# A change to a kernel

A Trainium2 kernel in raw Bass. Each change is traced through the code before it is run; then its result is given, and at the end why.

## The inputs

From the reference program:

~~~python
kernel_name = 'mk_seq_postln_d2_jaxref_r8_e5ca85'
~~~

The reference program's inputs, by name, type and shape:

~~~text
L0_attn_x: float32 [4, 512, 256]
L0_ffn_w_up_q: int32 [1024, 256]
L0_ffn_w_up_scale: float32 [1024, 4]
L0_ffn_b_up: float32 [1024]
L0_ffn_w_up_lora_a: float32 [256, 16]
L0_ffn_w_up_lora_b: float32 [16, 1024]
L0_ffn_w_down_q: int32 [256, 1024]
L0_ffn_w_down_scale: float32 [256, 16]
L0_ffn_b_down: float32 [256]
L0_ffn_w_down_lora_a: float32 [1024, 16]
L0_ffn_w_down_lora_b: float32 [16, 256]
L1_attn_W_key: float32 [64, 256]
L1_attn_W_value: float32 [64, 256]
L1_attn_W_output: float32 [256, 64]
L1_attn_W_shift: float32 [256, 256]
L1_attn_gate: float32 [256]
L1_attn_time_decay: float32 [64]
L1_attn_time_first: float32 [64]
L1_attn_ln_gamma: float32 [256]
L1_attn_ln_beta: float32 [256]
L1_ffn_gate_w: float32 [256, 8]
L1_ffn_w1: float32 [8, 256, 128]
L1_ffn_b1: float32 [8, 128]
L1_ffn_w2: float32 [8, 128, 256]
L1_ffn_b2: float32 [8, 256]
L1_ffn_shared_w1: float32 [256, 256]
L1_ffn_shared_b1: float32 [256]
L1_ffn_shared_w2: float32 [256, 256]
L1_ffn_shared_b2: float32 [256]
~~~

## The kernel

This version passes the check below. Parts that the changes do not touch are left out, as marked.

~~~python
from contextlib import ExitStack
import concourse.bass as bass
from concourse import mybir
F32 = mybir.dt.float32
F32R = mybir.dt.float32r
I32 = mybir.dt.int32
ALU = mybir.AluOpType
ACT = mybir.ActivationFunctionType
AX = mybir.AxisListType
P = 128
EPS = 1e-5
BLOCK = 64
RING = 3
FILLER = -3.0e38
TAKEN = 3.0e38
LN_SUMS, LN_STATS, LN_AGGR, LN_DONE = 2, 6, 10, 14
def post_ln_kernel(nc, x, up_q, up_scale, b_up, up_a, up_b, dn_q, dn_scale, b_down, dn_a, dn_b,
                   w_key, w_value, w_output, w_shift, gate, time_decay, time_first, ln_gamma,
                   ln_beta, gate_w, w1, b1, w2, b2, sw1, sb1, sw2, sb2, out):
    B, T, D = x.shape
    H = up_q.shape[0]
    R = up_a.shape[1]
    S = w_key.shape[0]
    E = gate_w.shape[1]
    DT, TT, HT = D // P, T // P, H // P
    SHT = sw1.shape[1] // P
    NU = E + SHT
    assert (D, T, S, E, w1.shape[2], B) == (256, 512, 64, 8, P, 4)
    with ExitStack() as ctx:
        def sb(name, shape, dt=F32):
            return ctx.enter_context(nc.sbuf_tensor(name, shape, dt))
        def pair(name, shape):
            return sb(name + "_hi", shape, F32R), sb(name + "_lo", shape, F32R)
        def sem(name):
            return ctx.enter_context(nc.semaphore(name))
        def f32(ap):
            return ap.bitcast(F32)
        bank = {n: ctx.enter_context(nc.psum_tensor(n, [P, 512], F32))
                for n in ("T0", "T1", "U0", "U1", "D0", "D1", "M0", "M1")}
        Tb = [bank["T0"], bank["T1"]]
        Ub = [bank["U0"], bank["U1"]]
        Db = [bank["D0"], bank["D1"]]
        Mb = [bank["M0"], bank["M1"]]
        def tok(banks, t):
            return banks[t // 2][:, (t % 2) * D:(t % 2 + 1) * D]
        ident = sb("ident", [P, P])
        up_hl = pair("up_w", [P, DT, H])
        dn_hl = pair("dn_w", [P, HT, D])
# ... lines 49 to 53 left out
        w2_hl = pair("w2_w", [P, E, D])
        sw1_hl = pair("sw1_w", [P, DT, SHT * P])
        sw2_hl = pair("sw2_w", [P, SHT, D])
        b2_hl = pair("b2_rows", [P, D])
        bup_c = sb("bup_c", [P, HT])
# ... lines 59 to 66 left out
        def view(buf, at, *shape):
            n = shape[0] * (shape[1] if len(shape) > 1 else 1) * (shape[2] if len(shape) > 2 else 1)
            ap = buf[:, at:at + n]
            if len(shape) == 2:
                return ap.rearrange("p (a b) -> p a b", a=shape[0])
            if len(shape) == 3:
                return ap.rearrange("p (a b c) -> p a b c", a=shape[0], b=shape[1])
            return ap
        w1r = view(stage_moe, 0, E, DT, P)
        w2r = view(stage_moe, E * D, E, D)
        GB = 4
# ... lines 78 to 84 left out
        x2 = view(stage_q, 0, TT, D)
        x1 = view(stage_q, TT * D, TT, D)
# ... lines 87 to 95 left out
        rbuf = [r_01[:, 0, :], r_01[:, 1, :], view(stage_lora, 2 * H, T)]
# ... lines 97 to 102 left out
        obuf = sb("obuf", [P, TT, D])
# ... lines 104 to 119 left out
        xin = sb("xin", [P, TT, D])
# ... lines 121 to 134 left out
        x3 = [x3_0, x1]
# ... lines 136 to 138 left out
        marked = sb("marked", [P, TT, 2 * E])
        chosen = sb("chosen", [P, TT, E])
        gexp = sb("gexp", [P, TT, E])
        gsum = sb("gsum", [P, TT])
        gates = sb("gates", [P, TT, E])
        gates_hi = sb("gates_hi", [P, TT, E], F32R)
        gAT_r = sb("gAT_r", [P, T], F32R)
        r_hi = [sb(f"r_hi{i}", [P, T], F32R) for i in range(RING)]
        r_lo = [sb(f"r_lo{i}", [P, T], F32R) for i in range(RING)]
        ysum = sb("ysum", [P, TT, D])
        stats = sb("stats", [P, TT, 6])
        mv = {n: sb(f"mv{n}", [P, TT, 2]) for n in range(1, 6)}
        veps = sb("veps", [P, TT])
        rstd = {n: sb(f"rstd{n}", [P, TT]) for n in range(1, 6)}
        ld_x = sem("ld_x")
        ld_up = sem("ld_up")
        ld_dn = sem("ld_dn")
        ld_l1 = sem("ld_l1")
        ld_bc = sem("ld_bc")
        ld_moe = sem("ld_moe")
        saved = sem("saved")
# ... lines 160 to 178 left out
        t_lo = {n: sem(f"lo_{n}") for n in t_ps}
        ln = {n: sem(f"ln{n}") for n in range(1, 6)}
# ... lines 181 to 192 left out
        hid_r = sem("hid_r")
        hid_hi = sem("hid_hi")
# ... lines 195 to 206 left out
        gT_ps = sem("gT_ps")
        gT_sb = sem("gT_sb")
        g_bc = sem("g_bc")
        mhid_ps = sem("mhid_ps")
        mhid_r = sem("mhid_r")
# ... lines 212 to 215 left out
        LN_OF = {1: (attn_ps, Mb), 2: (ffn_ps, Db), 3: (shift_ps, Mb), 4: (out_ps, Mb),
                 5: (moe_ps, Db)}
        N_GATE, N_SOFT, N_KV = 21, 5, 3
        L0 = [("x_split",), ("xT",), ("energy",), ("softmax",), ("PT",), ("attn",),
              ("ln_stats", 1), ("ln_apply", 1), ("x1T",)]
        L1 = [("x2T",), ("shift",), ("ln_stats", 3), ("ln_apply", 3), ("zT",), ("kv",), ("wkv",),
              ("outp",), ("ln_stats", 4), ("ln_apply", 4), ("x3T",), ("logits",), ("gating",),
              ("gT",)]
        def units(b, up, down, n, before=(), after=()):
            res = [(up, b, k) for k in range(LAG)] + list(before)
            for k in range(n):
                res += ([(up, b, k + LAG)] if k + LAG < n else []) + [(down, b, k)]
            return res
        LAG = 2
        def dense(f, m):
            res = units(f, "up", "down", HT) if f is not None else []
            if m is not None:
                rest = units(m, "eup", "edown", NU, before=[("gbias", m)])
                if f is not None:
                    res = res[:-2] + [rest[0], res[-2], rest[1], res[-1], ("ln_stats", f, 2), ("ln_apply", f, 2)]
                    rest = rest[LAG:]
                res += rest + [("ln_stats", m, 5), ("ln_apply", m, 5)]
            else:
                res += [("ln_stats", f, 2), ("ln_apply", f, 2)]
            return res
        def of(b, steps):
            return [(s[0], b, *s[1:]) for s in steps]
        def woven(main, side, at):
            res = []
            for i, s in enumerate(main):
                res.append(s)
                res += [side[n] for n, a in enumerate(at) if a == i]
            return res
        PLAN = {
            "start": [("x_split", 0), ("xT", 0), ("energy", 0), ("fold_up", 0), ("softmax", 0), ("PT", 0),
                      ("attn", 0), ("ln_stats", 0, 1), ("fold_down", 0), ("ln_apply", 0, 1), ("x1T", 0),
                      ("fold_l1", 0)],
            "first": [0, 1, 3, 4, 5, 7, 9, 11, 16],
            "L1": [0, 1, 2, 3, 4, 5, 6, 7, 8, 9, 10, 11, 12, 13],
            "L0": [20, 21, 24, 25, 27, 30, 32, 33, 39],
            "L1_last": [19, 20, 22, 23, 24, 26, 27, 29, 30, 31, 33, 34, 35, 37],
            "moe": 12,
        }
        PROLOGUE = PLAN["start"] + woven(dense(0, None), of(1, L0), PLAN["first"])
        PROLOGUE.insert(len(PLAN["start"]) + PLAN["moe"], ("fold_moe", 0))
        def middle(i):
            return woven(dense(i + 1, i), of(i, L1) + of(i + 2, L0), PLAN["L1"] + PLAN["L0"])
        LAST = (woven(dense(B - 1, B - 2), of(B - 2, L1) + of(B - 1, L1), PLAN["L1"] + PLAN["L1_last"])
                + dense(None, B - 1))
        def slot(b):
            return 1 if isinstance(b, int) and b == B - 1 else 0
        def run(eng, ops):
            for s in PROLOGUE:
                if s[0] in ops:
                    ops[s[0]](*s[1:])
            for i in range(B - 2):
                for s in middle(i):
                    if s[0] in ops:
                        ops[s[0]](*s[1:])
            for s in LAST:
                if s[0] in ops:
                    ops[s[0]](*s[1:])
        block = ctx.enter_context(nc.Block())
        @block.sync
        def _(sp):
            def load_x(b):
                sp.dma_start(xin[:], x[b].rearrange("(t p) d -> p t d", p=P)).then_inc(ld_x, 16)
            load_x(0)
            sp.dma_start(upq, up_q.rearrange("(k p) d -> p k d", p=P)).then_inc(ld_up, 16)
            sp.dma_start(ups[:], up_scale.rearrange("(k p) c -> p k c", p=P)).then_inc(ld_up, 16)
            sp.wait_ge(zeroed, 1)
            sp.dma_start(upa[:, :, 0:R], up_a.rearrange("(t p) r -> p t r", p=P)).then_inc(ld_up, 16)
            sp.dma_start(upb[0:R, :], up_b).then_inc(ld_up, 16)
            sp.dma_start(bup_c[:], b_up.rearrange("(k p) -> p k", p=P),
                         allow_slow_non_contiguous=True).then_inc(ld_up, 16)
            sp.dma_start(dnq, dn_q.rearrange("(t p) h -> p t h", p=P)).then_inc(ld_dn, 16)
            sp.dma_start(dns[:], dn_scale.rearrange("(t p) c -> p t c", p=P)).then_inc(ld_dn, 16)
            sp.dma_start(dna[:, :, 0:R], dn_a.rearrange("(k p) r -> p k r", p=P)).then_inc(ld_dn, 16)
            sp.dma_start(dnb[0:R, :], dn_b).then_inc(ld_dn, 16)
            sp.dma_start(w1r, w1.rearrange("e (t p) h -> p e t h", p=P)).then_inc(ld_moe, 16)
            sp.dma_start(w2r, w2.rearrange("e p d -> p e d")).then_inc(ld_moe, 16)
            sp.dma_start(sw1r, sw1.rearrange("(t p) h -> p t h", p=P)).then_inc(ld_moe, 16)
            sp.dma_start(sw2r, sw2.rearrange("(t p) d -> p t d", p=P)).then_inc(ld_moe, 16)
            sp.dma_start(b2r[1:1 + E, :], b2).then_inc(ld_moe, 16)
            sp.dma_start(b2r[1 + E:1 + 2 * E, :], b2).then_inc(ld_moe, 16)
            sp.dma_start(b2r[1 + 2 * E:2 + 2 * E, :], sb2.rearrange("(a d) -> a d", a=1)).then_inc(ld_moe, 16)
            sp.dma_start(b1_c[:, 0:E], b1.rearrange("e p -> p e"),
                         allow_slow_non_contiguous=True).then_inc(ld_moe, 16)
            sp.dma_start(b1_c[:, E:NU], sb1.rearrange("(k p) -> p k", p=P),
                         allow_slow_non_contiguous=True).then_inc(ld_moe, 16)
            sp.dma_start(gwr[:], gate_w.rearrange("(t p) e -> p t e", p=P)).then_inc(ld_moe, 16)
            sp.wait_ge(ln[1], LN_SUMS)
            load_x(1)
            def save(b):
                sp.wait_ge(ln[5], b * LN_DONE + LN_DONE)
                sp.dma_start(out[b].rearrange("(t p) d -> p t d", p=P), obuf[:]).then_inc(saved, 16)
            for i in range(B - 2):
                sp.wait_ge(ln[1], (i + 1) * LN_DONE + LN_SUMS)
                sp.dma_start(xin[:], x.rearrange("b (t p) d -> b p t d", p=P)[bass.ds(i + 2, 1)].rearrange("a p t d -> (a p) t d")).then_inc(ld_x, 16)
                sp.wait_ge(ln[5], i * LN_DONE + LN_DONE)
                sp.dma_start(out.rearrange("b (t p) d -> b p t d", p=P)[bass.ds(i, 1)].rearrange("a p t d -> (a p) t d"), obuf[:]).then_inc(saved, 16)
            for b in (B - 2, B - 1):
                save(b)
            sp.wait_ge(saved, 16 * (B + 1))
        @block.gpsimd
        def _(pool):
            g = nc.gpsimd
            g.memset(ident[:], 0.0).then_inc(id_ready, 1)
            pool.wait_ge(id_ready, 1)
            g.affine_select(out=ident[:], in_=ident[:], compare_op=ALU.not_equal, fill=1.0, base=0,
                            pattern=[[-1, P]], channel_multiplier=1).then_inc(id_ready, 1)
            for zero in (upa, upb, dna, dnb, b2r[:]):
# ... lines 328 to 331 left out
            def x_split(b):
                pool.wait_ge(ld_x, b * 16 + 16)
                if not (isinstance(b, int) and b < 2):
                    pool.wait_ge(shift_ps, (b - 2) * 2 + 2)
                g.tensor_copy(x_hl[0][:], xin[:]).then_inc(x_parts, 1)
                pool.wait_ge(x_parts, b * 2 + 1)
                g.tensor_tensor(x_hl[1][:], xin[:], f32(x_hl[0][:]), ALU.subtract).then_inc(x_parts, 1)
            def ln_stats(b, n):
                if n == 1:
                    pool.wait_ge(const_ready, 3)
                pool.wait_ge(ln[n], b * LN_DONE + LN_AGGR)
                g.tensor_scalar(veps[:], mv[n][:, :, 1], EPS, None, ALU.add).then_inc(ln_eps[n], 1)
                pool.wait_ge(ln_eps[n], b + 1)
                g.tensor_tensor(rstd[n][:], veps[:], mhalf[:], ALU.pow).then_inc(ln_r[n], 1)
            def bias_row(b):
                pool.wait_ge(ld_bc, 16 * 5)
                if isinstance(b, int) and b == 0:
                    pool.wait_ge(dn_lo, 4)
                else:
                    pool.wait_ge(ln[2], (b - 1) * LN_DONE + LN_SUMS)
                pool.wait_ge(ln[1], b * LN_DONE + LN_DONE)
                for t in range(TT):
                    op = g.tensor_tensor(x1res[:, t, :], x1[:, t, :], bdown_bc[:], ALU.add)
                    op.then_inc(res1, 1)
            def keep_row(b):
                pool.wait_ge(fold_a, 3)
                pool.wait_ge(fold_v, 8)
                pool.wait_ge(ln[2], b * LN_DONE + LN_DONE)
                for t in range(TT):
                    g.tensor_tensor(x2keep[:, t, :], x2[:, t, :], keep_bc[:], ALU.mult).then_inc(keep2, 1)
            def fold_moe(_):
                pool.wait_ge(ld_moe, 16 * 10)
                parts = [(gw_hl, gwr), (b2_hl, b2r), (w1_hl, w1r), (w2_hl, w2r), (sw1_hl, sw1r),
                         (sw2_hl, sw2r)]
                for n, (hl, raw) in enumerate(parts):
                    g.tensor_copy(hl[0][:], raw[:]).then_inc(wsplit, 1)
                    pool.wait_ge(wsplit, 2 * n + 1)
                    g.tensor_tensor(hl[1][:], raw[:], f32(hl[0][:]), ALU.subtract).then_inc(wsplit, 1)
            def fold_l1(_):
                pool.wait_ge(l1_ps, 2)
                g.memset(gA[:], 0.0).then_inc(const_ready, 1)
                pool.wait_ge(const_ready, 4)
                g.memset(gA[:, :, 1 + 2 * E:2 + 2 * E], 1.0).then_inc(const_ready, 1)
                g.memset(gB[:], 0.0).then_inc(const_ready, 1)
            def gT(b):
                pool.wait_ge(gT_sb, b * 3 + 1)
                for e in range(GB):
                    g.drain()
                    g.partition_broadcast(gbc[:, e, :], gAT[32 * e:32 * e + 1, :],
                                          channels=P).then_inc(g_bc, 1)
                g.drain()
            def eup(b, k):
                if k + GB < E:
                    pool.wait_ge(gT_sb, b * 3 + 2)
                    pool.wait_ge(mhid_g, b * E + k + 1)
                    g.drain()
                    g.partition_broadcast(gbc[:, k, :], gBT[32 * k:32 * k + 1, :],
                                          channels=P).then_inc(g_bc, 1)
                    g.drain()
            def ln_apply(b, n):
                if n == 1:
                    bias_row(b)
                if n == 2:
                    keep_row(b)
# ... lines 396 to 398 left out
        def _(act):
            a = nc.scalar
            for dst, src in ((bdown_bc, b_down), (gate_bc, gate), (gamma_bc, ln_gamma),
                             (beta_bc, ln_beta)):
                act.dma_start(dst[:], src.rearrange("(a d) -> a d", a=1).to_broadcast((P, D))).then_inc(ld_bc, 16)
            act.dma_start(gate_c[:, 0:DT], gate.rearrange("(t p) -> p t", p=P),
                          allow_slow_non_contiguous=True).then_inc(ld_bc, 16)
# ... lines 406 to 412 left out
            def turned(name, hl, b):
                for t in range(DT):
                    act.wait_ge(t_ps[name], b * DT + t + 1)
                    a.activation(hl[0][:, t, :], Tb[t][:], ACT.Copy).then_inc(t_hi[name], 1)
            def softmax(b):
                act.wait_ge(soft_v, b * N_SOFT + 2)
                for i in range(DT):
                    a.activation(prob[:, i, :], Mb[0][:, i * D:(i + 1) * D], ACT.Exp, bias=nmx[:, i:i + 1],
                                 accum_out=esum[:, i:i + 1]).then_inc(soft_e, 1)
            def PT(b):
                act.wait_ge(PT_ps, b + 1)
                a.activation(PT_hl[0][:].rearrange("p t d -> p (t d)"), Mb[1][:], ACT.Copy).then_inc(PT_hi, 1)
            def fold_up(_):
                act.wait_ge(lora_t, 1)
                a.activation(upaT[:], Db[1][:, 0:D], ACT.Copy).then_inc(lora_sb, 1)
                for i in range(2):
                    act.wait_ge(lora_t, 2 + i)
                    a.activation(dnaT[:, i * 512:(i + 1) * 512], Ub[i][:], ACT.Copy).then_inc(lora_sb, 1)
                for n in range(4):
                    act.wait_ge(up_ps, n + 1)
                    a.activation(up_hl[0][:, n // 2, (n % 2) * 512:(n % 2 + 1) * 512], (Db + Ub)[n][:],
                                 ACT.Copy).then_inc(up_hi, 1)
            def fold_down(_):
                for n in range(4):
                    act.wait_ge(dn_ps, n + 1)
                    a.activation(dn_hl[0][:, 2 * n:2 * n + 2, :].rearrange("p k d -> p (k d)"),
                                 (Db + Ub)[n][:], ACT.Copy).then_inc(dn_hi, 1)
                act.wait_ge(ld_bc, 16 * 5)
                a.activation(gate_bc[:], gate_bc[:], ACT.Tanh, scale=0.5).then_inc(fold_a, 1)
                a.activation(gate_c[:, DT:2 * DT], gate_c[:, 0:DT], ACT.Tanh, scale=0.5).then_inc(fold_a, 1)
                act.wait_ge(ld_l1, 16 * 7)
                a.activation(tdec[:, 1:2], tdec[:, 0:1], ACT.Exp).then_inc(fold_a, 1)
            def fold_l1(_):
                act.wait_ge(l1_ps, 1)
                a.activation(sh_hl[0][:].rearrange("p t d -> p (t d)"), Mb[0][:], ACT.Copy).then_inc(l1_hi, 1)
                act.wait_ge(l1_ps, 2)
                a.activation(kv_hl[0][:].rearrange("p t d -> p (t d)"), Mb[1][:, 0:D], ACT.Copy).then_inc(l1_hi, 1)
                a.activation(wo_hl[0][:], Mb[1][:, D:2 * D], ACT.Copy).then_inc(l1_hi, 1)
            def up(b, k):
                act.wait_ge(hid_ps, b * HT + k + 1)
                a.activation(rbuf[k % RING], Ub[k % 2][:], ACT.Relu, bias=bup_c[:, k:k + 1]).then_inc(hid_r, 1)
                act.wait_ge(hid_r, b * HT + k + 1)
                a.activation(r_hi[k % RING][:], rbuf[k % RING], ACT.Copy).then_inc(hid_hi, 1)
            def kv(b):
                act.wait_ge(kv_ps, b + 1)
                a.activation(tanh_k[S:2 * S, :], Mb[0][S:2 * S, :], ACT.Tanh, bias=kvc[S:2 * S, 1:2],
                             scale=0.5).then_inc(kv_act, 1)
                act.wait_ge(kv_act, b * 2 + 1)
                a.activation(ex_k[0:S, :], tanh_k[S:2 * S, :], ACT.Exp, bias=kvc[S:2 * S, 2:3],
                             scale=kvc[S:2 * S, 2:3]).then_inc(kv_act, 1)
            def states_hi(b):
                act.wait_ge(kv_v, b * N_KV + 2)
                a.activation(st_hl[0:S, :], states[0:S, :], ACT.Copy).then_inc(st_hi, 1)
            def gating(b):
                act.wait_ge(gate_v, b * N_GATE + 11)
                a.activation(gexp[:], gexp[:], ACT.Exp).then_inc(gate_e, 1)
            def gT(b):
                act.wait_ge(gT_ps, b * 2 + 1)
                a.activation(gAT, Tb[0][:], ACT.Copy).then_inc(gT_sb, 1)
                act.wait_ge(gT_ps, b * 2 + 2)
                a.activation(gBT, Tb[1][:], ACT.Copy).then_inc(gT_sb, 1)
                a.activation(gAT_r[:], Tb[0][:], ACT.Copy).then_inc(gT_sb, 1)
            def eup(b, k):
                r = (HT + k) % RING
                act.wait_ge(mhid_ps, b * NU + k + 1)
                a.activation(rbuf[r], Ub[k % 2][:], ACT.Gelu, bias=b1_c[:, k:k + 1]).then_inc(mhid_r, 1)
                if k < E:
                    act.wait_ge(mhid_g, b * E + k + 1)
                else:
                    act.wait_ge(mhid_r, b * NU + k + 1)
                a.activation(r_hi[r][:], rbuf[r], ACT.Copy).then_inc(mhid_hi, 1)
            run(act, {
                "xT": lambda b: turned("xT", xT_hl, b), "x1T": lambda b: turned("x1T", x1T_hl, b),
                "x2T": lambda b: turned("x2T", x2T_hl, b), "zT": lambda b: turned("zT", zT_hl, b),
                "x3T": lambda b: turned("x3T", x3T_hl[slot(b)], b), "softmax": softmax, "PT": PT,
# ... lines 488 to 490 left out
        def _(dve):
            v = nc.vector
            v.memset(pad[:], 0.0).then_inc(saved, 16)
            v.memset(decay[:], 1.0).then_inc(const_ready, 1)
            def turned(name, hl, b):
                for t in range(DT):
                    dve.wait_ge(t_hi[name], b * DT + t + 1)
                    v.tensor_tensor(hl[1][:, t, :], Tb[t][:], f32(hl[0][:, t, :]), ALU.subtract).then_inc(t_lo[name], 1)
            def ln_stats(b, n):
                ready, banks = LN_OF[n]
                res = {1: xin, 2: x1res, 3: x2keep, 4: x2, 5: x3[slot(b)]}[n]
                base = b * LN_DONE
                if n == 2:
                    dve.wait_ge(res1, b * TT + TT)
                if n == 3:
                    dve.wait_ge(keep2, b * TT + TT)
                for i in range(2):
                    dve.wait_ge(ready, b * 2 + i + 1)
                    v.tensor_tensor(ysum[:, 2 * i:2 * i + 2, :].rearrange("p t d -> p (t d)"), banks[i][:],
                                    res[:, 2 * i:2 * i + 2, :].rearrange("p t d -> p (t d)"),
                                    ALU.add).then_inc(ln[n], 1)
                for t in range(TT):
                    dve.wait_ge(ln[n], base + t // 2 + 1 if t < 2 else base + LN_SUMS + t - 2 + (0 if t == 2 else 0))
                    v.bn_stats(stats[:, t, :], ysum[:, t, :]).then_inc(ln[n], 1)
                for t in range(TT):
                    dve.wait_ge(ln[n], base + LN_SUMS + TT)
                    v.bn_aggr(mv[n][:, t, :], stats[:, t, :]).then_inc(ln[n], 1)
            def ln_apply(b, n):
                dst = {1: x1, 2: x2, 3: z, 4: x3[slot(b)], 5: obuf}[n]
                if n == 5:
                    dve.wait_ge(saved, b * 16 + 16)
                dve.wait_ge(ln_r[n], b + 1)
                for t in range(TT):
                    v.tensor_scalar(dst[:, t, :], ysum[:, t, :], mv[n][:, t, 0:1], rstd[n][:, t:t + 1],
                                    ALU.subtract, ALU.mult).then_inc(ln[n], 1)
            def softmax(b):
                base = b * N_SOFT
                dve.wait_ge(energy_ps, b + 1)
                v.tensor_reduce(mx[:], Mb[0][:].rearrange("p (i j) -> p i j", i=DT), AX.X, ALU.max).then_inc(soft_v, 1)
                dve.wait_ge(soft_v, base + 1)
                v.tensor_scalar(nmx[:], mx[:], -1.0, None, ALU.mult).then_inc(soft_v, 1)
                dve.wait_ge(soft_e, b * DT + DT)
                v.reciprocal(erec[:], esum[:]).then_inc(soft_v, 1)
                dve.wait_ge(soft_v, base + 3)
                for i in range(DT):
                    v.tensor_scalar(prob[:, i, :], prob[:, i, :], erec[:, i:i + 1], None, ALU.mult).then_inc(soft_v, 1)
            def PT(b):
                dve.wait_ge(PT_hi, b + 1)
                v.tensor_tensor(PT_hl[1][:].rearrange("p t d -> p (t d)"), Mb[1][:],
                                f32(PT_hl[0][:]).rearrange("p t d -> p (t d)"), ALU.subtract).then_inc(PT_lo, 1)
            def dequant(dst, q, scale, n):
                v.scalar_tensor_tensor(
                    out=dst.rearrange("p k (c j) -> p (k c) j", j=BLOCK),
                    in0=q.rearrange("p k (c j) -> p (k c) j", j=BLOCK), scalar=-7.5,
                    in1=scale[:].rearrange("p k (c a) -> p (k c) a", a=1).to_broadcast((P, n, BLOCK)),
                    op0=ALU.add, op1=ALU.mult).then_inc(fold_v, 1)
            def fold_up(_):
                dve.wait_ge(ld_up, 16 * 5)
                dequant(wq, upq, ups, HT * D // BLOCK)
                for n in range(4):
                    dst = (slice(None), n // 2, slice((n % 2) * 512, (n % 2 + 1) * 512))
                    dve.wait_ge(up_hi, n + 1)
                    v.tensor_tensor(up_hl[1][dst], (Db + Ub)[n][:], f32(up_hl[0][dst]), ALU.subtract).then_inc(up_lo, 1)
            def fold_down(_):
                dve.wait_ge(ld_dn, 16 * 4)
# ... lines 556 to 566 left out
                for t in range(DT):
                    v.tensor_scalar(shr[:, t, :], shr[:, t, :], gate_c[:, t:t + 1], None, ALU.mult).then_inc(fold_v, 1)
                v.tensor_tensor(kvb, kvr[:], beta_bc[:], ALU.mult).then_inc(fold_v, 1)
                v.tensor_tensor(kvr[:], kvr[:], gamma_bc[:], ALU.mult).then_inc(fold_v, 1)
                dve.wait_ge(fold_v, 8)
                v.tensor_reduce(kvc[:, 0:1], kvb, AX.X, ALU.add).then_inc(fold_v, 1)
                dve.wait_ge(fold_v, 9)
                v.tensor_scalar(kvc[:, 1:2], kvc[:, 0:1], 0.5, None, ALU.mult).then_inc(fold_v, 1)
                dve.wait_ge(fold_a, 3)
                v.tensor_scalar(kvc[:, 2:3], tdec[:, 1:2], -0.5, None, ALU.mult).then_inc(fold_v, 1)
                dve.wait_ge(const_ready, 3)
                v.tensor_scalar(decay[0:S, :], decay[0:S, :], tdec[0:S, 1:2], None, ALU.mult).then_inc(fold_v, 1)
            def fold_l1(_):
                dve.wait_ge(l1_hi, 1)
                v.tensor_tensor(sh_hl[1][:].rearrange("p t d -> p (t d)"), Mb[0][:],
                                f32(sh_hl[0][:]).rearrange("p t d -> p (t d)"), ALU.subtract).then_inc(l1_lo, 1)
                dve.wait_ge(l1_hi, 3)
                v.tensor_tensor(kv_hl[1][:].rearrange("p t d -> p (t d)"), Mb[1][:, 0:D],
                                f32(kv_hl[0][:]).rearrange("p t d -> p (t d)"), ALU.subtract).then_inc(l1_lo, 1)
                v.tensor_tensor(wo_hl[1][:], Mb[1][:, D:2 * D], f32(wo_hl[0][:]), ALU.subtract).then_inc(l1_lo, 1)
            def up(b, k):
                dve.wait_ge(hid_hi, b * HT + k + 1)
                r = k % RING
                v.tensor_tensor(r_lo[r][:], rbuf[r], f32(r_hi[r][:]), ALU.subtract).then_inc(hid_lo, 1)
            def recur(b):
                dve.wait_ge(kv_act, b * 2 + 2)
                if isinstance(b, int) and b == 0 or True:
                    dve.wait_ge(fold_v, 12)
                v.scalar_tensor_tensor(out=wkv[0:S, :], in0=Mb[0][0:S, :], scalar=kvc[0:S, 0:1],
                                       in1=ex_k[0:S, :], op0=ALU.add, op1=ALU.mult).then_inc(kv_v, 1)
                dve.wait_ge(kv_v, b * N_KV + 1)
                v.tensor_tensor_scan(states[0:S, :], decay[0:S, :], wkv[0:S, :], 0.0, ALU.mult, ALU.add).then_inc(kv_v, 1)
                dve.wait_ge(st_hi, b + 1)
                v.tensor_tensor(st_hl[S:2 * S, :], states[0:S, :], f32(st_hl[0:S, :]), ALU.subtract).then_inc(kv_v, 1)
            def gating(b):
                base, n = b * N_GATE, [0]
                def step(op):
                    op.then_inc(gate_v, 1)
                    n[0] += 1
                def settle():
                    dve.wait_ge(gate_v, base + n[0])
                dve.wait_ge(logit_ps, b + 1)
                dve.wait_ge(const_ready, 6)
# ... lines 610 to 631 left out
                step(v.tensor_copy(gates_hi[:], gates[:]))
                step(v.tensor_copy(gA[:].rearrange("p t (j c) -> p t j c", c=32)[:, :, :, 0], gates[:, :, 0:4]))
                step(v.tensor_copy(gB[:].rearrange("p t (j c) -> p t j c", c=32)[:, :, :, 0], gates[:, :, 4:8]))
                settle()
                step(v.tensor_copy(gA[:, :, 1:1 + E], f32(gates_hi[:])))
                step(v.tensor_tensor(gA[:, :, 1 + E:1 + 2 * E], gates[:], f32(gates_hi[:]), ALU.subtract))
                while n[0] < N_GATE:
                    step(v.memset(pad[:], 0.0))
            def eup(b, k):
                r = (HT + k) % RING
                if k < E:
                    dve.wait_ge(mhid_r, b * NU + k + 1)
                    dve.wait_ge(g_bc, b * E + k + 1)
                    v.tensor_tensor(rbuf[r], rbuf[r], gbc[:, k % GB, :], ALU.mult).then_inc(mhid_g, 1)
                dve.wait_ge(mhid_hi, b * NU + k + 1)
                v.tensor_tensor(r_lo[r][:], rbuf[r], f32(r_hi[r][:]), ALU.subtract).then_inc(mhid_lo, 1)
            run(dve, {
                "xT": lambda b: turned("xT", xT_hl, b), "x1T": lambda b: turned("x1T", x1T_hl, b),
                "x2T": lambda b: turned("x2T", x2T_hl, b), "zT": lambda b: turned("zT", zT_hl, b),
                "x3T": lambda b: turned("x3T", x3T_hl[slot(b)], b), "softmax": softmax, "PT": PT,
                "ln_stats": ln_stats, "ln_apply": ln_apply, "fold_up": fold_up, "fold_down": fold_down,
                "fold_l1": fold_l1, "up": up, "wkv": recur, "gating": gating, "eup": eup})
        @block.tensor
        def _(pe):
            mm = nc.tensor.matmul
            def three(dst, w_hl, m_hl, cols, rows, first, last):
                for i, (w, m) in enumerate(((0, 0), (0, 1), (1, 0))):
                    op = mm(dst, w_hl[w][cols], m_hl[m][rows], start=first and i == 0,
                            stop=last and i == 2, skip_group_check=True)
                return op
            def turn(src, name, after, b, count):
                for t in range(DT):
                    for c in range(TT):
                        if t == 0:
                            pe.wait_ge(after, b * count + count - TT + c + 1)
                        op = nc.tensor.transpose(Tb[t][:, c * P:(c + 1) * P], src[:, c, t * P:(t + 1) * P], ident[:])
                    op.then_inc(t_ps[name], 1)
            def xT(b):
                pe.wait_ge(id_ready, 2)
                pe.wait_ge(ld_x, b * 16 + 16)
                for t in range(DT):
                    for c in range(TT):
                        op = nc.tensor.transpose(Tb[t][:, c * P:(c + 1) * P], xin[:, c, t * P:(t + 1) * P], ident[:])
                    op.then_inc(t_ps["xT"], 1)
            def energy(b):
                pe.wait_ge(x_parts, b * 2 + 2)
                for i in range(DT):
                    for c in range(TT):
                        op = three(Mb[0][:, i * D:(i + 1) * D], x_hl, x_hl, (slice(None), c, slice(i * P, (i + 1) * P)),
                                   (slice(None), c, slice(None)), c == 0, c == TT - 1)
                op.then_inc(energy_ps, 1)
            def PT(b):
                pe.wait_ge(soft_v, b * N_SOFT + 5)
                for j in range(DT):
                    for i in range(DT):
                        op = nc.tensor.transpose(Mb[1][:, j * D + i * P:j * D + (i + 1) * P],
                                                 prob[:, i, j * P:(j + 1) * P], ident[:])
                op.then_inc(PT_ps, 1)
            def attn(b):
                pe.wait_ge(PT_lo, b + 1)
                pe.wait_ge(t_lo["xT"], b * DT + DT)
                for c in range(TT):
                    for j in range(DT):
                        op = three(tok(Mb, c), xT_hl, PT_hl, (slice(None), j, slice(c * P, (c + 1) * P)),
                                   (slice(None), j, slice(None)), j == 0, j == DT - 1)
                    if c % 2:
                        op.then_inc(attn_ps, 1)
# ... lines 699 to 733 left out
            def fold_l1(_):
                pe.wait_ge(ln[1], LN_SUMS)
                pe.wait_ge(fold_v, 8)
                for t in range(DT):
# ... lines 738 to 745 left out
                op.then_inc(l1_ps, 1)
            def x1T(b):
                turn(x1, "x1T", ln[1], b, LN_DONE)
            def up(b, k):
                if k == 0:
                    pe.wait_ge(dn_lo, 4)
                    pe.wait_ge(t_lo["x1T"], b * DT + DT)
                if k >= 2:
                    pe.wait_ge(hid_r, b * HT + k - 1)
                for t in range(DT):
                    op = three(Ub[k % 2][:], up_hl, x1T_hl, (slice(None), t, slice(k * P, (k + 1) * P)),
                               (slice(None), t, slice(None)), t == 0, t == DT - 1)
                op.then_inc(hid_ps, 1)
            def down_of(k, r, hl, first, last):
                for c in range(TT):
                    op = three(tok(Db, c), (r_hi[r], r_lo[r]), hl, (slice(None), slice(c * P, (c + 1) * P)),
                               (slice(None), k if hl is not sw2_hl else k - E, slice(None)), first and c % 2 == 0, last)
                    if last and c % 2:
                        op.then_inc(moe_ps if hl is not dn_hl else ffn_ps, 1)
            def down(b, k):
                pe.wait_ge(hid_lo, b * HT + k + 1)
                down_of(k, k % RING, dn_hl, k == 0, k == HT - 1)
            def x2T(b):
                turn(x2, "x2T", ln[2], b, LN_DONE)
            def shift(b):
                pe.wait_ge(l1_lo, 3)
                pe.wait_ge(t_lo["x2T"], b * DT + DT)
                for c in range(TT):
                    s = (c + TT // 2) % TT
                    for t in range(DT):
                        op = three(tok(Mb, c), x2T_hl, sh_hl, (slice(None), t, slice(s * P, (s + 1) * P)),
                                   (slice(None), t, slice(None)), t == 0, t == DT - 1)
                    if c % 2:
                        op.then_inc(shift_ps, 1)
            def zT(b):
                turn(z, "zT", ln[3], b, LN_DONE)
            def kv(b):
                pe.wait_ge(t_lo["zT"], b * DT + DT)
                for t in range(DT):
                    op = three(Mb[0][:], kv_hl, zT_hl, (slice(None), t, slice(None)), (slice(None), t, slice(None)),
                               t == 0, t == DT - 1)
                op.then_inc(kv_ps, 1)
            def outp(b):
                pe.wait_ge(kv_v, b * N_KV + 3)
                for c in range(TT):
                    for n in range(2):
                        op = mm(tok(Mb, c), st_hl[:, c * P:(c + 1) * P], wo_hl[n][:], start=n == 0, stop=n == 1,
                                skip_group_check=True)
                    if c % 2:
                        op.then_inc(out_ps, 1)
            def x3T(b):
                turn(x3[slot(b)], "x3T", ln[4], b, LN_DONE)
            def logits(b):
                pe.wait_ge(wsplit, 12)
                pe.wait_ge(t_lo["x3T"], b * DT + DT)
                for c in range(TT):
                    for t in range(DT):
                        op = three(Mb[1][:, c * E:(c + 1) * E], x3T_hl[slot(b)], gw_hl,
                                   (slice(None), t, slice(c * P, (c + 1) * P)), (slice(None), t, slice(None)),
                                   t == 0, t == DT - 1)
                op.then_inc(logit_ps, 1)
            def gT(b):
                pe.wait_ge(gate_v, b * N_GATE + N_GATE)
                for n, src in enumerate((gA, gB)):
                    for c in range(TT):
                        op = nc.tensor.transpose(Tb[n][:, c * P:(c + 1) * P], src[:, c, :], ident[:])
                    op.then_inc(gT_ps, 1)
            def eup(b, k):
                if k == 0:
                    pe.wait_ge(wsplit, 12)
                if k >= 2:
                    pe.wait_ge(mhid_r, b * NU + k - 1)
                elif not (isinstance(b, int) and b == B - 1):
                    pe.wait_ge(hid_r, (b + 1) * HT + HT - 1 + k)
                w, cols = (w1_hl, (slice(None), k)) if k < E else (sw1_hl, (slice(None),))
                for t in range(DT):
                    at = (*cols, t, slice(None)) if k < E else (slice(None), t, slice((k - E) * P, (k - E + 1) * P))
                    op = three(Ub[k % 2][:], w, x3T_hl[slot(b)], at, (slice(None), t, slice(None)), t == 0, t == DT - 1)
                op.then_inc(mhid_ps, 1)
            def gbias(b):
                pe.wait_ge(gT_sb, b * 3 + 3)
                pe.wait_ge(ln[2], (b + 1) * LN_DONE + LN_SUMS) if not (isinstance(b, int) and b == B - 1) else \
                    pe.wait_ge(ln[5], (b - 1) * LN_DONE + LN_SUMS)
                for c in range(TT):
                    for n in range(2):
                        mm(tok(Db, c), gAT_r[:, c * P:(c + 1) * P], b2_hl[n][:], start=n == 0 and c % 2 == 0, stop=False,
                           skip_group_check=True)
            def edown(b, k):
                pe.wait_ge(mhid_lo, b * NU + k + 1)
                down_of(k, (HT + k) % RING, w2_hl if k < E else sw2_hl, False, k == NU - 1)
            run(pe, {"xT": xT, "energy": energy, "PT": PT, "attn": attn, "fold_up": fold_up, "fold_down": fold_down,
                     "fold_l1": fold_l1, "x1T": x1T, "up": up, "down": down, "x2T": x2T, "shift": shift, "zT": zT,
                     "kv": kv, "outp": outp, "x3T": x3T, "logits": logits, "gT": gT, "eup": eup, "gbias": gbias,
                     "edown": edown})
_INS = ["L0_attn_x", "L0_ffn_w_up_q", "L0_ffn_w_up_scale", "L0_ffn_b_up", "L0_ffn_w_up_lora_a",
        "L0_ffn_w_up_lora_b", "L0_ffn_w_down_q", "L0_ffn_w_down_scale", "L0_ffn_b_down",
        "L0_ffn_w_down_lora_a", "L0_ffn_w_down_lora_b", "L1_attn_W_key", "L1_attn_W_value",
        "L1_attn_W_output", "L1_attn_W_shift", "L1_attn_gate", "L1_attn_time_decay",
        "L1_attn_time_first", "L1_attn_ln_gamma", "L1_attn_ln_beta", "L1_ffn_gate_w", "L1_ffn_w1",
        "L1_ffn_b1", "L1_ffn_w2", "L1_ffn_b2", "L1_ffn_shared_w1", "L1_ffn_shared_b1",
        "L1_ffn_shared_w2", "L1_ffn_shared_b2"]
def kernel(**inputs):
# ... lines 848 to 852 left out
    for name in _INS:
        a = np.ascontiguousarray(inputs[name])
        arrays[f"in_{name}"] = a
        args.append(nc.dram_tensor(f"in_{name}", a.shape, mybir.dt.from_np(a.dtype), kind="ExternalInput").ap())
    shape = inputs["L0_attn_x"].shape
    args.append(nc.dram_tensor("out_x", shape, F32, kind="ExternalOutput").ap())
# ... lines 859 to 862 left out
~~~

## The check

Each version is built for the chip and then run in the instruction-level simulator with its race detector on. The run must end, and the outputs must be finite and agree with the reference within bounds. A version can fail by a data race, a semaphore race, a deadlock, NaN or inf, wrong values, a read of memory that it has not written, or a refusal by the build. The simulator fills memory that was never written with NaN and refuses most reads of bytes that still belong to an earlier tile. The race detector takes semaphore waits and drains, with what follows from them, as order. Queue order serves between TensorE's matmuls and transposes, except in the row-tile case below; on another engine it does not order a compute instruction's write after an earlier compute instruction's read, whatever the distance. It also counts as data races, when nothing orders them, two engines on one PSUM bank and 32-partition quadrant, reads included; two matmuls from different row tiles of one tiling mode into one bank and quadrant; and two Pool instructions in which different Q7 cores both read or both write the same 16 partitions, the cores being counted from each operand's start partition. A wait on an engine's compute instruction covers its earlier compute instructions. Most reads of SBUF or PSUM bytes last written under another tensor's name are refused, padding included.

## Change 1, to the kernel above

~~~diff
--- before.py
+++ after.py
@@ -145,7 +145,6 @@
         gAT_r = sb("gAT_r", [P, T], F32R)
         r_hi = [sb(f"r_hi{i}", [P, T], F32R) for i in range(RING)]
         r_lo = [sb(f"r_lo{i}", [P, T], F32R) for i in range(RING)]
-        ysum = sb("ysum", [P, TT, D])
         stats = sb("stats", [P, TT, 6])
         mv = {n: sb(f"mv{n}", [P, TT, 2]) for n in range(1, 6)}
         veps = sb("veps", [P, TT])
@@ -227,16 +226,19 @@
                 res += ([(up, b, k + LAG)] if k + LAG < n else []) + [(down, b, k)]
             return res
         LAG = 2
-        def dense(f, m):
-            res = units(f, "up", "down", HT) if f is not None else []
+        def dense(m, f):
+            res = []
             if m is not None:
-                rest = units(m, "eup", "edown", NU, before=[("gbias", m)])
-                if f is not None:
-                    res = res[:-2] + [rest[0], res[-2], rest[1], res[-1], ("ln_stats", f, 2), ("ln_apply", f, 2)]
+                res = units(m, "eup", "edown", NU, before=[("gbias", m)])
+            if f is not None:
+                rest = units(f, "up", "down", HT)
+                if m is not None:
+                    res[-2:] = [rest[0], res[-2], rest[1], res[-1]]
                     rest = rest[LAG:]
-                res += rest + [("ln_stats", m, 5), ("ln_apply", m, 5)]
-            else:
-                res += [("ln_stats", f, 2), ("ln_apply", f, 2)]
+            if m is not None:
+                res += [("ln_stats", m, 5), ("ln_apply", m, 5)]
+            if f is not None:
+                res += rest + [("ln_stats", f, 2), ("ln_apply", f, 2)]
             return res
         def of(b, steps):
             return [(s[0], b, *s[1:]) for s in steps]
@@ -251,24 +253,25 @@
                       ("attn", 0), ("ln_stats", 0, 1), ("fold_down", 0), ("ln_apply", 0, 1), ("x1T", 0),
                       ("fold_l1", 0)],
             "first": [0, 1, 3, 4, 5, 7, 9, 11, 16],
-            "L1": [0, 1, 2, 3, 4, 5, 6, 7, 8, 9, 10, 11, 12, 13],
-            "L0": [20, 21, 24, 25, 27, 30, 32, 33, 39],
-            "L1_last": [19, 20, 22, 23, 24, 26, 27, 29, 30, 31, 33, 34, 35, 37],
+            "second": [0, 1, 2, 3, 4, 5, 6, 7, 9, 10, 11, 12, 14, 17],
+            "L0": [0, 1, 2, 4, 6, 8, 10, 11, 13],
+            "L1": [14, 15, 17, 18, 20, 24, 25, 27, 30, 31, 33, 34, 36, 38],
+            "last": [0, 1, 3, 4, 6, 7, 8, 10, 12, 13, 15, 16, 18, 20],
             "moe": 12,
         }
-        PROLOGUE = PLAN["start"] + woven(dense(0, None), of(1, L0), PLAN["first"])
+        PROLOGUE = PLAN["start"] + woven(dense(None, 0), of(1, L0), PLAN["first"])
         PROLOGUE.insert(len(PLAN["start"]) + PLAN["moe"], ("fold_moe", 0))
+        PROLOGUE += woven(dense(None, 1), of(0, L1), PLAN["second"])
         def middle(i):
-            return woven(dense(i + 1, i), of(i, L1) + of(i + 2, L0), PLAN["L1"] + PLAN["L0"])
-        LAST = (woven(dense(B - 1, B - 2), of(B - 2, L1) + of(B - 1, L1), PLAN["L1"] + PLAN["L1_last"])
-                + dense(None, B - 1))
+            return woven(dense(i - 1, i + 1), of(i + 1, L0) + of(i, L1), PLAN["L0"] + PLAN["L1"])
+        LAST = woven(dense(B - 2, None), of(B - 1, L1), PLAN["last"]) + dense(B - 1, None)
         def slot(b):
             return 1 if isinstance(b, int) and b == B - 1 else 0
         def run(eng, ops):
             for s in PROLOGUE:
                 if s[0] in ops:
                     ops[s[0]](*s[1:])
-            for i in range(B - 2):
+            for i in range(1, B - 1):
                 for s in middle(i):
                     if s[0] in ops:
                         ops[s[0]](*s[1:])
@@ -309,11 +312,11 @@
             def save(b):
                 sp.wait_ge(ln[5], b * LN_DONE + LN_DONE)
                 sp.dma_start(out[b].rearrange("(t p) d -> p t d", p=P), obuf[:]).then_inc(saved, 16)
-            for i in range(B - 2):
-                sp.wait_ge(ln[1], (i + 1) * LN_DONE + LN_SUMS)
-                sp.dma_start(xin[:], x.rearrange("b (t p) d -> b p t d", p=P)[bass.ds(i + 2, 1)].rearrange("a p t d -> (a p) t d")).then_inc(ld_x, 16)
-                sp.wait_ge(ln[5], i * LN_DONE + LN_DONE)
-                sp.dma_start(out.rearrange("b (t p) d -> b p t d", p=P)[bass.ds(i, 1)].rearrange("a p t d -> (a p) t d"), obuf[:]).then_inc(saved, 16)
+            for i in range(1, B - 1):
+                sp.wait_ge(ln[1], i * LN_DONE + LN_SUMS)
+                sp.dma_start(xin[:], x.rearrange("b (t p) d -> b p t d", p=P)[bass.ds(i + 1, 1)].rearrange("a p t d -> (a p) t d")).then_inc(ld_x, 16)
+                sp.wait_ge(ln[5], (i - 1) * LN_DONE + LN_DONE)
+                sp.dma_start(out.rearrange("b (t p) d -> b p t d", p=P)[bass.ds(i - 1, 1)].rearrange("a p t d -> (a p) t d"), obuf[:]).then_inc(saved, 16)
             for b in (B - 2, B - 1):
                 save(b)
             sp.wait_ge(saved, 16 * (B + 1))
@@ -450,9 +453,9 @@
                 a.activation(wo_hl[0][:], Mb[1][:, D:2 * D], ACT.Copy).then_inc(l1_hi, 1)
             def up(b, k):
                 act.wait_ge(hid_ps, b * HT + k + 1)
-                a.activation(rbuf[k % RING], Ub[k % 2][:], ACT.Relu, bias=bup_c[:, k:k + 1]).then_inc(hid_r, 1)
+                a.activation(rbuf[(NU + k) % RING], Ub[k % 2][:], ACT.Relu, bias=bup_c[:, k:k + 1]).then_inc(hid_r, 1)
                 act.wait_ge(hid_r, b * HT + k + 1)
-                a.activation(r_hi[k % RING][:], rbuf[k % RING], ACT.Copy).then_inc(hid_hi, 1)
+                a.activation(r_hi[(NU + k) % RING][:], rbuf[(NU + k) % RING], ACT.Copy).then_inc(hid_hi, 1)
             def kv(b):
                 act.wait_ge(kv_ps, b + 1)
                 a.activation(tanh_k[S:2 * S, :], Mb[0][S:2 * S, :], ACT.Tanh, bias=kvc[S:2 * S, 1:2],
@@ -473,7 +476,7 @@
                 a.activation(gBT, Tb[1][:], ACT.Copy).then_inc(gT_sb, 1)
                 a.activation(gAT_r[:], Tb[0][:], ACT.Copy).then_inc(gT_sb, 1)
             def eup(b, k):
-                r = (HT + k) % RING
+                r = k % RING
                 act.wait_ge(mhid_ps, b * NU + k + 1)
                 a.activation(rbuf[r], Ub[k % 2][:], ACT.Gelu, bias=b1_c[:, k:k + 1]).then_inc(mhid_r, 1)
                 if k < E:
@@ -498,30 +501,31 @@
                     v.tensor_tensor(hl[1][:, t, :], Tb[t][:], f32(hl[0][:, t, :]), ALU.subtract).then_inc(t_lo[name], 1)
             def ln_stats(b, n):
                 ready, banks = LN_OF[n]
+                y = {1: x1, 2: x2, 3: z, 4: x3[slot(b)], 5: obuf}[n]
                 res = {1: xin, 2: x1res, 3: x2keep, 4: x2, 5: x3[slot(b)]}[n]
                 base = b * LN_DONE
                 if n == 2:
                     dve.wait_ge(res1, b * TT + TT)
                 if n == 3:
                     dve.wait_ge(keep2, b * TT + TT)
+                if n == 5:
+                    dve.wait_ge(saved, b * 16 + 16)
                 for i in range(2):
                     dve.wait_ge(ready, b * 2 + i + 1)
-                    v.tensor_tensor(ysum[:, 2 * i:2 * i + 2, :].rearrange("p t d -> p (t d)"), banks[i][:],
+                    v.tensor_tensor(y[:, 2 * i:2 * i + 2, :].rearrange("p t d -> p (t d)"), banks[i][:],
                                     res[:, 2 * i:2 * i + 2, :].rearrange("p t d -> p (t d)"),
                                     ALU.add).then_inc(ln[n], 1)
                 for t in range(TT):
-                    dve.wait_ge(ln[n], base + t // 2 + 1 if t < 2 else base + LN_SUMS + t - 2 + (0 if t == 2 else 0))
-                    v.bn_stats(stats[:, t, :], ysum[:, t, :]).then_inc(ln[n], 1)
+                    dve.wait_ge(ln[n], base + t // 2 + 1)
+                    v.bn_stats(stats[:, t, :], y[:, t, :]).then_inc(ln[n], 1)
                 for t in range(TT):
                     dve.wait_ge(ln[n], base + LN_SUMS + TT)
                     v.bn_aggr(mv[n][:, t, :], stats[:, t, :]).then_inc(ln[n], 1)
             def ln_apply(b, n):
                 dst = {1: x1, 2: x2, 3: z, 4: x3[slot(b)], 5: obuf}[n]
-                if n == 5:
-                    dve.wait_ge(saved, b * 16 + 16)
                 dve.wait_ge(ln_r[n], b + 1)
                 for t in range(TT):
-                    v.tensor_scalar(dst[:, t, :], ysum[:, t, :], mv[n][:, t, 0:1], rstd[n][:, t:t + 1],
+                    v.tensor_scalar(dst[:, t, :], dst[:, t, :], mv[n][:, t, 0:1], rstd[n][:, t:t + 1],
                                     ALU.subtract, ALU.mult).then_inc(ln[n], 1)
             def softmax(b):
                 base = b * N_SOFT
@@ -586,7 +590,7 @@
                 v.tensor_tensor(wo_hl[1][:], Mb[1][:, D:2 * D], f32(wo_hl[0][:]), ALU.subtract).then_inc(l1_lo, 1)
             def up(b, k):
                 dve.wait_ge(hid_hi, b * HT + k + 1)
-                r = k % RING
+                r = (NU + k) % RING
                 v.tensor_tensor(r_lo[r][:], rbuf[r], f32(r_hi[r][:]), ALU.subtract).then_inc(hid_lo, 1)
             def recur(b):
                 dve.wait_ge(kv_act, b * 2 + 2)
@@ -638,7 +642,7 @@
                 while n[0] < N_GATE:
                     step(v.memset(pad[:], 0.0))
             def eup(b, k):
-                r = (HT + k) % RING
+                r = k % RING
                 if k < E:
                     dve.wait_ge(mhid_r, b * NU + k + 1)
                     dve.wait_ge(g_bc, b * E + k + 1)
@@ -669,6 +673,8 @@
             def xT(b):
                 pe.wait_ge(id_ready, 2)
                 pe.wait_ge(ld_x, b * 16 + 16)
+                if not (isinstance(b, int) and b < 2):
+                    pe.wait_ge(gT_sb, (b - 2) * 3 + 3)
                 for t in range(DT):
                     for c in range(TT):
                         op = nc.tensor.transpose(Tb[t][:, c * P:(c + 1) * P], xin[:, c, t * P:(t + 1) * P], ident[:])
@@ -752,6 +758,8 @@
                     pe.wait_ge(t_lo["x1T"], b * DT + DT)
                 if k >= 2:
                     pe.wait_ge(hid_r, b * HT + k - 1)
+                elif not (isinstance(b, int) and b < 2):
+                    pe.wait_ge(mhid_r, (b - 2) * NU + NU - 1 + k)
                 for t in range(DT):
                     op = three(Ub[k % 2][:], up_hl, x1T_hl, (slice(None), t, slice(k * P, (k + 1) * P)),
                                (slice(None), t, slice(None)), t == 0, t == DT - 1)
@@ -764,8 +772,14 @@
                         op.then_inc(moe_ps if hl is not dn_hl else ffn_ps, 1)
             def down(b, k):
                 pe.wait_ge(hid_lo, b * HT + k + 1)
-                down_of(k, k % RING, dn_hl, k == 0, k == HT - 1)
+                if k == 0 and not (isinstance(b, int) and b < 2):
+                    pe.wait_ge(ln[5], (b - 2) * LN_DONE + LN_SUMS)
+                down_of(k, (NU + k) % RING, dn_hl, k == 0, k == HT - 1)
             def x2T(b):
+                if not (isinstance(b, int) and b == B - 1):
+                    pe.wait_ge(t_lo["x1T"], (b + 1) * DT + DT)
+                else:
+                    pe.wait_ge(gT_sb, (b - 1) * 3 + 3)
                 turn(x2, "x2T", ln[2], b, LN_DONE)
             def shift(b):
                 pe.wait_ge(l1_lo, 3)
@@ -832,7 +846,7 @@
                            skip_group_check=True)
             def edown(b, k):
                 pe.wait_ge(mhid_lo, b * NU + k + 1)
-                down_of(k, (HT + k) % RING, w2_hl if k < E else sw2_hl, False, k == NU - 1)
+                down_of(k, k % RING, w2_hl if k < E else sw2_hl, False, k == NU - 1)
             run(pe, {"xT": xT, "energy": energy, "PT": PT, "attn": attn, "fold_up": fold_up, "fold_down": fold_down,
                      "fold_l1": fold_l1, "x1T": x1T, "up": up, "down": down, "x2T": x2T, "shift": shift, "zT": zT,
                      "kv": kv, "outp": outp, "x3T": x3T, "logits": logits, "gT": gT, "eup": eup, "gbias": gbias,
~~~

### Trace

1. The diff, in order.
   - `ysum` goes.
   - `dense(m, f)` puts expert units before dense units.
   - PLAN, PROLOGUE, `middle`, LAST: the loop runs i = 1, 2.
   - SP: load and save indices shift (xin, obuf, `ld_x`, `saved`).
   - ACT, DVE, PE: ring slots become `(NU + k) % RING` and `k % RING` (rbuf, r_hi, r_lo).
   - `ln_stats` sums into `y`, which is x1, x2, z, x3 or obuf; the `saved` wait moves there; the bn_stats wait changes; `ln_apply` works in place.
   - PE gains waits in `xT` and `x2T` (T banks), `up` (U banks) and `down` (D banks).

2. Sizes. `fold_up` fills 2 x 512 columns per k-tile, so H = 1024 and HT = 8. The old dense(f, m) list has 16 + (2NU + 1) + 4 entries, and old index 39 must exist, so NU ≥ 10. With NU = 10 the list has 41 entries, the reading used below. New lengths are 18 for f only, 23 for m only, 41 for both. Largest indices 17, 20 and 38 fit, so no side step drops out.

3. Order of `middle(i)`, m = i-1, f = i+1: eup0, x_split(i+1), eup1, xT, gbias, energy, … ln_stats1 at 10, ln_apply1 at 11, x1T(i+1) at 13, x2T(i) at 14, shift at 15, LN3 at 17/18, up0 at 19, ed8, zT at 20, up1, ed9, ln_stats5/ln_apply5 of i-1 at 23/24, kv, up2, down0 at 26, wkv and outp, LN4 at 30/31, x3T at 33, logits, gating, gT(i) at 38, LN2(i+1) at 39/40. Both the side order (L0(0), L0(1), L1(0), L0(2), L1(1), …) and the dense order (f0, f1, m0, f2, m1, f3, m2, m3) match the old ones; their relative offset moves.

4. T banks. gT(0) is followed by xT(2), which waits `gT_sb` ≥ 3, all three ACT copies. xT to x1T closes through attn's `t_lo["xT"]`. x1T(i+1) to x2T(i) closes by the new `(b + 1) * DT + DT`; x2T(3) follows gT(2) and waits for 9. For xT(1), up(0,0) stands before it on PE and waits `t_lo["x1T"]`. The later turns are separated by shift, kv and logits.

5. U banks. eup(0,0) waits hid_r ≥ 15, the read of up(1,6) from U0; k = 1 waits 16. up(2,0) waits mhid_r ≥ 9 (eup 8, U0), and up(2,1) waits 10. Is eup(3,0) unguarded? PE has already passed edown(2,9), whose `mhid_lo` comes after that GELU. up(1,0) likewise follows down(0,7).

6. D banks. down(2,0) waits ln[5] ≥ 2, m0's sums; for b = 3 it is 16. gbias(0) waits ln[2] ≥ 16, and gbias(3) waits ln[5] ≥ 30. down(1,0) has no wait of its own. PE earlier ran x2T(0), which waits ln[2] up to 14, beyond both sums.

7. M banks. shift(i) overwrites attn(i+1). It waits `t_lo["x2T"]`, incremented by DVE after ln_stats(i+1,1); a wait covers earlier DVE work. energy(i+2) follows logits(i), whose `t_lo["x3T"]` comes after the LN4 sums. PT on M1 waits `soft_v`, after gating's read.

8. Ring. m uses slots 0,1,2,…,0; f continues 1,2,…,2; the next m starts at 0. up0 is unit 10 and stands after ed7, so a reused slot's reader precedes it on PE. f0 to f1 and m2 to m3 do not continue the count: eup(2,9) and eup(3,0) share slot 0. PE issues eup(3,0) after edown(2,9), and ACT waits for `mhid_ps`, which covers the reader.

9. SP. i = 1: ln[1] ≥ 16, load x(2), ln[5] ≥ 14, save 0. i = 2: ln[1] ≥ 30, load x(3), save 1. Then saves 2 and 3. `saved` ends at 16 + 64 = 80, the final wait. ln_stats(1,5) needs 32, reached after save 0. No cycle.

10. In-place LN: is an old reader still live at the earlier write?
   - x1: Pool's `bias_row(0)` reads x1, and ln_stats(1,1) no longer waits `ln_r` before writing. x_split(1) comes after bias_row(0) on Pool, energy(1) waits `x_parts` ≥ 4, and DVE waits attn_ps. The chain holds; x1T(0) is earlier on PE.
   - x2: ln_stats(1,2) comes after ln_stats(0,4), the last reader; keep_row(0) was awaited through `keep2`.
   - z: shift_ps follows zT(b-1).
   - x3_0: ln_stats(i,4) at 30 comes after ln_stats(i-1,5) at 23, whose completion bn_stats waits for; x3T(i-1) is earlier on PE.
   - x1 as x3[1]: `res1` was awaited for b = 3.
   - obuf: the `saved` wait now precedes the sum, which is the new first write.

11. If x3_0 or z lies in stage_moe, does the write now escape fold_moe? `ln_stats(0,3)` first waits `keep2`, incremented by Pool's keep_row(0) after fold_moe. That order is kept.

12. bn_stats: t = 0, 1 wait base+1 and t = 2, 3 wait base+2, matching the halves of y; bn_aggr waits base+6. `ln_apply` overwrites y only after ln_r, which follows base+10. Each ln_stats is followed by its ln_apply before another ln_stats, so shared `stats` is safe. DVE sums take one PSUM and one SBUF input, which the Trainium skill allows on its PSUM page.

13. One place stays open. In `"start"`, ln_stats(0,1) now writes x1, in stage_q, before fold_down on DVE; formerly the write came after. The views upq, dnq and wq, and most of fold_down, are left out. dnq is loaded without a wait right after upq, so the two cannot share bytes. Whether fold_down touches x1's half of stage_q is not printed, and no printed line shows that it does.

14. Other waits. bias_row(1) waits for ln_stats(0,2), a later step that needs only bias_row(0) and down(0,·). gbc: Pool's gT(i) waits gT_sb, behind gating(i) on DVE, after the eup(i-1) products. Every other wait points to the same or an earlier plan step.

15. Weighing. No printed line gives a fault. The riskiest new access is the early x1 write in ln_stats(b,1): for later trips the x_parts to attn_ps chain closes it, while the first trip depends on the unseen layout of stage_q. A pass is forecast; failing that, a race or wrong values from the x1 overlap in fold_down.

Verdict before the run: it passes the check (chance of passing: 71 in 100).

### Result

The version passed the check.

## Why change 1 passed

A near version failed with a data race:

~~~text
PsumBankConflict: PSUM bank conflict (core 0): Activation READ(T0) and the earlier PE WRITE(T0) both use PSUM bank 0, partitions 0-31, and nothing orders them: the earlier instruction is PE instruction #596 and engine Activation is only synchronized with PE instructions through #576.
Prior Instruction I-2661 :  PE Matmult out=[dt.float32@T0_set+384:[[512, 128], [1, 128]]] in=[dt.float32@ident_set:[[128, 128], [1, 128]], dt.float32@xin_set+768:[[1024, 128], [1, 128]]] start_tensor_calc=True stop_tensor_calc=True is_transpose=True tile_size=(128, 128) tile_position=(0, 0)  update:S[ps_xT]++1
[cut]
~~~

From that version to this one:

~~~diff
--- before.py
+++ after.py
@@ -674,4 +674,6 @@
                 pe.wait_ge(id_ready, 2)
                 pe.wait_ge(ld_x, b * 16 + 16)
+                if not (isinstance(b, int) and b < 2):
+                    pe.wait_ge(gT_sb, (b - 2) * 3 + 3)
                 for t in range(DT):
                     for c in range(TT):
@@ -777,4 +779,6 @@
                 if not (isinstance(b, int) and b == B - 1):
                     pe.wait_ge(t_lo["x1T"], (b + 1) * DT + DT)
+                else:
+                    pe.wait_ge(gT_sb, (b - 1) * 3 + 3)
                 turn(x2, "x2T", ln[2], b, LN_DONE)
             def shift(b):
~~~

The easiest place to break was bank T0 when `xT(2)` follows `gT(0)`. In the kernel before the change, `gbias(i)` stood on the PE queue before `xT(i+2)`, and its `pe.wait_ge(gT_sb, b * 3 + 3)` held PE until ACT had copied T0 and T1. The new `middle` runs eup0, eup1, xT and only then gbias, so that protection comes too late. The line that replaces it is `pe.wait_ge(gT_sb, (b - 2) * 3 + 3)` in `xT`: for b = 2 it needs 3, all three copies of `gT(0)`.

The near version lacks it. Its message names a PE transpose from `xin` into T0 that updates `ps_xT`, unordered with an Activation read of T0. The read is not printed, but it is likely the first copy, `a.activation(gAT, Tb[0][:], ACT.Copy)`: the four gB transposes, six matmuls in each of eup0 and eup1, and four xT transposes make the 20 from #576 to #596.

The second added line covers a like gap at `x2T(3)`, which follows eup(2,0) but precedes `gbias(2)`; it needs 9. Its lone removal was not run. The deciding rule, two engines on one PSUM bank and quadrant need an order, is in the message, and the Trainium skill's PSUM page says the same.

On a chip. No chip run of this version is shown, and a pass in the simulator leaves that open.

The trace in hindsight. The forecast was right. Step 4 decided it: it gives `gT_sb` ≥ 3 for xT(2) and 9 for x2T(3), both correct, though it does not say that gbias had supplied the order for xT(2). Step 3 is false in "down0 at 26, wkv and outp": wkv is woven after index 25, so it precedes down0; only outp, after 27, follows. Steps 11 and 13 rested on left-out layout, and step 13 also on the part of fold_down left out; the pass settles, for the simulator, that the early x1 write meets no race there. Step 13 is false in "without a wait right after upq": `sp.wait_ge(zeroed, 1)` and four other loads stand between, though that wait is on `zeroed`, not on fold_up's read of upq. Step 15 ranked that write as riskiest, while the near version shows T0 to be the tight place.

To carry over. When a schedule change moves a PE step ahead of one whose wait had protected a PSUM bank, as `xT` moved ahead of `gbias`, check that the moved step itself, or a step still ahead of it on PE, waits for every copy out of that bank.
